# A change to a kernel

A Trainium2 kernel in raw Bass. Each change is traced through the code before it is run; then its result is given, and at the end why.

## The inputs

From the reference program:

~~~python
kernel_name = 'mk_conv_preact_d1_conv_nchw128_846b3b'
_drawn_inputs = setup_inputs
def setup_inputs(seed: int = 0):
    np.random.seed(seed)
    _w = jnp.asarray
    def _rec_inputs():
        import jax
        import jax.numpy as jnp
        _gk = jax.random.key(seed)
        x = -0.0001142 + 0.9999 * jax.random.normal(jax.random.fold_in(_gk, 1), (64, 128, 36, 100), jnp.float32)
        return x
    x = _rec_inputs()
    def _L0_conv_setup():
        import jax, jax.numpy as jnp
        import numpy as np
        B, C, H, W = (64, 128, 36, 100)
        KSZ = 9
        PAD = 4
        key = jax.random.key(seed)
        k1, k2 = jax.random.split(key, 2)
        x = jax.random.normal(k1, (B, C, H, W), dtype=jnp.float32)
        kernel = jax.random.normal(k2, (C, KSZ, 1, C), dtype=jnp.float32) * 0.02
        bias = jnp.zeros((C,), dtype=jnp.float32)
        return {'x': x, 'kernel': kernel, 'bias': bias}
    _L0_conv_all = _L0_conv_setup()
    _L0_conv_in = {k: v for k, v in _L0_conv_all.items() if k in ('kernel', 'bias', )}
    del _L0_conv_all
    return {
        "x": x,
        "L0_conv_kernel": _L0_conv_in["kernel"],
        "L0_conv_bias": _L0_conv_in["bias"],
    }
def setup_inputs(seed=0):
    import zlib
    import numpy as np
    out = dict(_drawn_inputs(seed))
    spreads = {'L0_conv_bias': (0.0, 0.1)}
    factors = {}
    for name, (base, spread) in spreads.items():
        noise = np.random.default_rng([zlib.crc32(name.encode()), seed]).standard_normal(out[name].shape)
        drawn = base * np.exp(spread * noise) if base else spread * noise
        out[name] = jnp.asarray(drawn.astype(out[name].dtype))
    for name, factor in factors.items():
        out[name] = (out[name] * factor).astype(out[name].dtype)
    return out
~~~

## The kernel

This version passes the check below. Parts that the changes do not touch are left out, as marked.

~~~python
import concourse.bass as bass
from concourse import mybir
from contextlib import ExitStack
def conv_scan_kernel(nc: bass.Bass, x: bass.AP, taps: bass.AP, bias: bass.AP, out: bass.AP):
    f32 = mybir.dt.float32
    ALU = mybir.AluOpType
    ACT = mybir.ActivationFunctionType
    IMAGES, C, H, W = x.shape
    TAPS = taps.shape[1]
    PAD = TAPS // 2
    NORM_GROUP = 4
    EPS = 1e-5
    CHAINS = (0, 1)
    G = 8
    GROUPS = IMAGES // (len(CHAINS) * G)
# ... lines 16 to 44 stand in the diff
        return (c * GROUPS + g) * G
    ctx = ExitStack()
    with ctx:
        def sb(name, shape, dt=f32):
            return ctx.enter_context(nc.sbuf_tensor(name, shape, dt))
        def sem(name):
            return ctx.enter_context(nc.semaphore(name))
# ... lines 52 to 65 stand in the diff
        bn = per_chain(lambda n: sb(n, [C, G, BN]), "bn")
        mean_var = per_chain(lambda n: sb(n, [C, G, 2]), "mean_var")
        minus_base = per_chain(lambda n: sb(n, [C, G]), "minus_base")
        sums = per_chain(lambda n: sb(n, [C, 2, 2, G]), "sums")
        sum_work = per_chain(lambda n: sb(n, [C, 5, G]), "sum_work")
        unused = sb("unused", [C, 2, HALF], mybir.dt.bfloat16)
        stat = per_chain(lambda n: sb(n, [C, 6, G]), "stat")
        norm = per_chain(lambda n: sb(n, [C, 2, 2, G]), "norm")
        group_mean = sb("group_mean", [C, C])
        warm = sb("warm", [C, 1])
# ... lines 76 to 87 stand in the diff
        x_loaded = [[sem(f"x_loaded{c}_{s}") for s in range(XS)] for c in CHAINS]
        x_stored = [[sem(f"x_stored{c}_{s}") for s in range(XS)] for c in CHAINS]
        stat_loaded = [sem(f"stat_loaded{s}") for s in range(SLOTS)]
        stat_taken = [sem(f"stat_taken{s}") for s in range(SLOTS)]
        mask_cleared = sem("mask_cleared")
# ... lines 93 to 114 stand in the diff
        stats_step = per_chain(sem, "stats_step")
        mean_in = per_chain(sem, "mean_in")
        mean_out = per_chain(sem, "mean_out")
        var_in = per_chain(sem, "var_in")
        var_out = per_chain(sem, "var_out")
        var_eps = per_chain(sem, "var_eps")
        root_ready = per_chain(sem, "root_ready")
        warmed = sem("warmed")
        block = ctx.enter_context(nc.Block())
        def x_row(c, n):
            k, r = divmod(n, R)
# ... lines 126 to 138 stand in the diff
            half_slot[c, g, j] = slot
            half_use[c, g, j] = uses[slot]
            uses[slot] += 1
        for c in CHAINS:
            for j in range(2 * G):
                place_half(c, 0, j, j % SLOTS)
        for g in range(1, GROUPS):
            for j in range(2 * G):
                for c in CHAINS:
                    place_half(c, g, j, 2 * c + j % 2)
        def summed(g):
            return range(0, G, 2) if g == 0 else range(G)
        def summed_before(g):
            return G // 2 + G * (g - 1) if g else 0
# ... lines 153 to 158 stand in the diff
                slot, use = half_slot[c, g, j], half_use[c, g, j]
                b, half = divmod(j, 2)
                if use:
                    sp.wait_ge(stat_taken[slot], use)
                sp.dma_start(
                    stat_in[:, slot, :],
                    x_view[:, first_image(c, g) + b, half * HALF:(half + 1) * HALF],
                ).then_inc(stat_loaded[slot], 16)
            def load(c, k):
                g, part = divmod(k, CHUNKS)
                if k >= XS:
                    sp.wait_ge(x_stored[c][k % XS], 16 * (k // XS))
                sp.dma_start(
                    xr[c][:, k % XS, :, :],
                    x_view[:, first_image(c, g):first_image(c, g) + G, part * R * W:(part + 1) * R * W],
                ).then_inc(x_loaded[c][k % XS], 16)
            def store(c, k):
                g, part = divmod(k, CHUNKS)
                sp.wait_ge(row_final[c], R * (k + 1))
                sp.dma_start(
                    out_view[:, first_image(c, g):first_image(c, g) + G, part * R * W:(part + 1) * R * W],
                    xr[c][:, k % XS, :, :],
                ).then_inc(x_stored[c][k % XS], 16)
            for j in range(SLOTS):
                load_half(0, 0, j)
            sp.dma_start(spare[:, 0:TAPS * C], taps.rearrange("c k one o -> c (k one o)")).then_inc(weights_loaded, 16)
            sp.dma_start(bias_col[:, :], bias.rearrange("(c one) -> c one", one=1)).then_inc(weights_loaded, 16)
# ... lines 186 to 190 left out
            load(0, 1)
            for j in range(2 * G):
                load_half(1, 0, j)
            load(1, 0)
            load(0, 2)
            load(1, 1)
            load(1, 2)
# ... lines 198 to 215 stand in the diff
        @block.gpsimd
        def _(pool):
            nc.gpsimd.memset(group_mean[:, :], 1.0 / NORM_GROUP).then_inc(mask_cleared, 1)
            blocks = group_mean[:, :].rearrange("p (a b) -> p a b", b=NORM_GROUP)
            pool.wait_ge(mask_cleared, 1)
            nc.gpsimd.affine_select(out=blocks, in_=blocks, compare_op=ALU.is_ge, fill=0.0, base=0,
                                    pattern=[[-NORM_GROUP, C // NORM_GROUP], [0, NORM_GROUP]],
                                    channel_multiplier=1).then_inc(mask_cleared, 1)
            pool.wait_ge(mask_cleared, 2)
            nc.gpsimd.affine_select(out=blocks, in_=blocks, compare_op=ALU.is_ge, fill=0.0,
# ... lines 226 to 255 stand in the diff
                                 start=True, stop=True).then_inc(mean_out[c], 1)
            def average_variances(c, g):
                pe.wait_ge(var_in[c], g + 1)
                nc.tensor.matmul(variance_ps, group_mean[:, :], stat[c][:, 1, :],
# ... lines 260 to 284 stand in the diff
                g = k // CHUNKS
                if first == 0:
                    act.wait_ge(x_loaded[c][k % XS], 16 * (k // XS + 1))
                    act.wait_ge(stats_step[c], STAT_STEPS * (g + 1))
# ... lines 289 to 305 stand in the diff
                slot, use = half_slot[c, g, j], half_use[c, g, j]
                if g and j == 0:
                    act.wait_ge(mean_in[c], g)
                act.wait_ge(stat_loaded[slot], 16 * (use + 1))
                if half == 0:
                    nc.scalar.activation(minus_base[c][:, b:b + 1], stat_in[:, slot, 0:1], ACT.Copy,
                                         scale=-1.0).then_inc(base_taken[c], 1)
                    act.wait_ge(base_taken[c], summed_before(g) + summed(g).index(b) + 1)
                if taken:
                    act.wait_ge(sum_taken, len(taken))
                nc.scalar.activation(unused[:, 0, :], stat_in[:, slot, :], ACT.Identity,
                                     bias=minus_base[c][:, b:b + 1],
                                     accum_out=sums[c][:, 0, half, b:b + 1]).then_inc(sum_taken, 1)
                if taken:
                    act.wait_ge(stat_taken[taken[-1][0]], taken[-1][1] + 1)
                nc.scalar.activation(unused[:, 1, :], stat_in[:, slot, :], ACT.Square,
                                     bias=minus_base[c][:, b:b + 1],
                                     accum_out=sums[c][:, 1, half, b:b + 1]).then_inc(stat_taken[slot], 1)
                taken.append((slot, use))
            def roots(c, g):
                act.wait_ge(var_eps[c], g + 1)
                nc.scalar.activation(stat[c][:, 3, :], stat[c][:, 2, :], ACT.Sqrt).then_inc(root_ready[c], 1)
            act.wait_ge(warmed, 1)
            nc.scalar.activation(warm[:, 0:1], warm[:, 0:1], ACT.Sqrt)
            for b in summed(0):
# ... lines 331 to 363 stand in the diff
                slot, use = half_slot[c, g, j], half_use[c, g, j]
                dve.wait_ge(stat_loaded[slot], 16 * (use + 1))
                for at in range(PIECES):
                    i = 6 * (half * PIECES + at)
                    last = nc.vector.bn_stats(bn[c][:, b, i:i + 6],
                                              stat_in[:, slot, at * PIECE:(at + 1) * PIECE])
                last.then_inc(stat_taken[slot], 1)
            def channel_stats(c, g):
# ... lines 372 to 375 left out
                images, count = summed(g), H * W
# ... lines 377 to 379 left out
                last = 2 * images[-1] + 1
                dve.wait_ge(stat_taken[half_slot[c, g, last]], half_use[c, g, last] + 1)
                nc.vector.tensor_tensor(total, sums[c][:, :, 0, of], sums[c][:, :, 1, of],
                                        ALU.add).then_inc(sums_step[c], 1)
                dve.wait_ge(sums_step[c], base + 1)
                nc.vector.tensor_scalar(mean, total[:, 0, :], 1.0 / count, None, ALU.mult).then_inc(sums_step[c], 1)
                dve.wait_ge(sums_step[c], base + 2)
                nc.vector.tensor_tensor(square, mean, mean, ALU.mult).then_inc(sums_step[c], 1)
                nc.vector.tensor_tensor(mean_var[c][:, of, 0], mean, minus_base[c][:, of], ALU.subtract)
                dve.wait_ge(sums_step[c], base + 3)
                nc.vector.scalar_tensor_tensor(mean_var[c][:, of, 1], total[:, 1, :], 1.0 / count, square,
                                               ALU.mult, ALU.subtract).then_inc(mean_in[c], 1)
            def group_variance(c, g):
                base = STAT_STEPS * g
                dve.wait_ge(mean_out[c], g + 1)
                nc.vector.tensor_tensor(stat[c][:, 4, :], mean_var[c][:, :, 0], mean_ps,
                                        ALU.subtract).then_inc(stats_step[c], 1)
                nc.vector.tensor_scalar(stat[c][:, 0, :], mean_ps, -1.0, None, ALU.mult)
                dve.wait_ge(stats_step[c], base + 1)
                nc.vector.tensor_tensor(stat[c][:, 5, :], stat[c][:, 4, :], stat[c][:, 4, :],
                                        ALU.mult).then_inc(stats_step[c], 1)
                dve.wait_ge(stats_step[c], base + 2)
                nc.vector.tensor_tensor(stat[c][:, 1, :], stat[c][:, 5, :], mean_var[c][:, :, 1],
                                        ALU.add).then_inc(var_in[c], 1)
            def variance_eps(c, g):
                dve.wait_ge(var_out[c], g + 1)
                nc.vector.tensor_scalar(stat[c][:, 2, :], variance_ps, EPS, None,
                                        ALU.add).then_inc(var_eps[c], 1)
            def scale_and_shift(c, g):
                base = STAT_STEPS * g
                scale, shift = norm[c][:, g % 2, 0, :], norm[c][:, g % 2, 1, :]
                dve.wait_ge(root_ready[c], g + 1)
                nc.vector.reciprocal(stat[c][:, 4, :], stat[c][:, 3, :]).then_inc(stats_step[c], 1)
                dve.wait_ge(stats_step[c], base + 3)
                nc.vector.tensor_tensor(stat[c][:, 5, :], stat[c][:, 4, :], stat[c][:, 4, :],
                                        ALU.mult).then_inc(stats_step[c], 1)
                dve.wait_ge(stats_step[c], base + 4)
                nc.vector.tensor_tensor(stat[c][:, 3, :], stat[c][:, 5, :], stat[c][:, 2, :],
                                        ALU.mult).then_inc(stats_step[c], 1)
                dve.wait_ge(stats_step[c], base + 5)
                nc.vector.tensor_scalar(stat[c][:, 5, :], stat[c][:, 3, :], -0.5, 1.5, ALU.mult,
                                        ALU.add).then_inc(stats_step[c], 1)
                dve.wait_ge(stats_step[c], base + 6)
                nc.vector.tensor_tensor(scale, stat[c][:, 4, :], stat[c][:, 5, :],
                                        ALU.mult).then_inc(stats_step[c], 1)
# ... lines 425 to 485 stand in the diff
                group_variance(c, g)
# ... lines 487 to 494 stand in the diff
                dve.wait_ge(weights_loaded, 32)
                nc.vector.tensor_tensor(outer, a0, a2, ALU.add).then_inc(weights_step, 1)
                nc.vector.scalar_tensor_tensor(mixed, a2, 4.0, a0, ALU.mult, ALU.add).then_inc(weights_step, 1)
                nc.vector.tensor_scalar(w[:, 0, :, :], a0, 0.5, None, ALU.mult)
# ... lines 499 to 505 stand in the diff
                nc.vector.tensor_scalar(w[:, 1, :, :], w[:, 1, :, :], 0.5, None, ALU.mult)
                nc.vector.tensor_scalar(w[:, 2, :, :], w[:, 2, :, :], 1.0 / 6.0, None, ALU.mult)
                nc.vector.tensor_scalar(w[:, 3, :, :], w[:, 3, :, :], -1.0 / 6.0, None,
                                        ALU.mult).then_inc(weights_step, 1)
            dve.wait_ge(pads_cleared, 1)
            taken = range(1, G, 2)
            for b in taken:
                for half in range(2):
# ... lines 514 to 536 stand in the diff
                    if r == MEANS:
                        group_variance(c, g + 1)
                    if r == VARIANCES:
# ... lines 540 to 545 stand in the diff
    from concourse import mybir
    from concourse.bass_utils import run_bass_kernel_spmd
    nc = bacc.Bacc("TRN2", target_bir_lowering=False, num_devices=1)
    arrays, args = {}, []
    for name, a in (("x", x), ("taps", L0_conv_kernel), ("bias", L0_conv_bias)):
        a = np.ascontiguousarray(a)
        arrays[f"in_{name}"] = a
# ... lines 553 to 557 left out
~~~

## The check

Each version is built for the chip and then run in the instruction-level simulator with its race detector on. The run must end, and the outputs must be finite and agree with the reference within bounds. A version can fail by a data race, a semaphore race, a deadlock, NaN or inf, wrong values, a read of memory that it has not written, or a refusal by the build. The simulator fills memory that was never written with NaN and refuses most reads of bytes that still belong to an earlier tile.

## Change 1, to the kernel above

~~~diff
--- before.py
+++ after.py
@@ -16,29 +16,31 @@
     STEPS = GROUPS * H
     M = 3
     BLOCKS = TAPS // M
-    U = -(-W // M)
-    N = G * U
-    V = U + BLOCKS - 1
-    Q = M * V
-    S = G * V
     STREAMS = 2 * M - 1
+    U = W // M + 1
+    K = U + BLOCKS - 1
+    S = G * K
+    PLANE = S + 2
     R = 3
     CHUNKS = H // R
     ALL_CHUNKS = GROUPS * CHUNKS
     XS, NS = 3, 2
-    NORM_AT = ((0, 4), (4, 8))
+    NORM_AT = (None, (0, 4), (4, 8))
     HALF = H // 2 * W
     PIECES = 4
     PIECE = HALF // PIECES
     SLOTS = 4
     BN = 2 * PIECES * 6
-    LEAD = 4
-    TURNS = ([(0, n) for n in range(LEAD)]
-             + [t for n in range(LEAD, STEPS) for t in ((0, n), (1, n - LEAD))]
-             + [(1, n) for n in range(STEPS - LEAD, STEPS)])
-    TAKE_FROM = LEAD + 2
-    TAKE_END = TAKE_FROM + 2 * G
-    AGGREGATE, MEANS, VARIANCES, SCALES = TAKE_END + 1, TAKE_END + 2, TAKE_END + 3, TAKE_END + 4
+    LEAD, TAKE_STEPS = 5, 4
+    def units(step):
+        return [(c, step - LEAD * c) for c in CHAINS if 0 <= step - LEAD * c < STEPS]
+    FIRST_TAKES = list(range(6, 15)) + list(range(16, 30, 2))
+    TAKES = (list(range(2, 7)) + list(range(8, 30, 2)), list(range(2, 26, 2)) + list(range(25, 29)))
+    AGGREGATE, MEANS, VARIANCES, SCALES = 30, 31, 32, 33
+    def taken_in(c, n):
+        g, r = divmod(n, H)
+        rows = TAKES[c] if g or c else FIRST_TAKES
+        return (g + 1, rows.index(r)) if g + 1 < GROUPS and r in rows else None
     x_view = x.rearrange("b c h w -> c b (h w)")
     out_view = out.rearrange("b c h w -> c b (h w)")
     def first_image(c, g):
@@ -52,14 +54,14 @@
         def per_chain(make, name):
             return [make(f"{name}{c}") for c in CHAINS]
         xr = per_chain(lambda n: sb(n, [C, XS, G, R * W]), "xr")
-        xn = per_chain(lambda n: sb(n, [C, NS, G, R * W]), "xn")
-        y = per_chain(lambda n: sb(n, [C, G, M * U]), "y")
-        q = per_chain(lambda n: sb(n, [C, Q * G + M]), "q")
+        xn = per_chain(lambda n: sb(n, [C, NS, R, M, S]), "xn")
+        positive = per_chain(lambda n: sb(n, [C, G, W]), "positive")
+        z = per_chain(lambda n: sb(n, [C, 6 * PLANE + 2]), "z")
         e = per_chain(lambda n: sb(n, [C, M, S]), "e")
-        f = per_chain(lambda n: sb(n, [C, M - 1, S]), "f")
-        streams = per_chain(lambda n: sb(n, [C, STREAMS - 1, S]), "streams")
-        plus_one = per_chain(lambda n: sb(n, [C, N]), "plus_one")
-        part = per_chain(lambda n: sb(n, [C, 4, N]), "part")
+        middle = per_chain(lambda n: sb(n, [C, 2, S]), "middle")
+        ends = per_chain(lambda n: sb(n, [C, 2, S]), "ends")
+        plus_one = per_chain(lambda n: sb(n, [C, G, U]), "plus_one")
+        part = per_chain(lambda n: sb(n, [C, 2, G, U]), "part")
         w = sb("w", [C, STREAMS, BLOCKS, C])
         bias_col = sb("bias_col", [C, 1])
         stat_in = sb("stat_in", [C, SLOTS, HALF])
@@ -76,12 +78,10 @@
         def bank(name):
             return ctx.enter_context(nc.psum_tensor(name, [C, 512], f32))
         one_ps = bank("one_ps")
-        minus_ps = per_chain(bank, "minus_ps")
-        two_ps = per_chain(bank, "two_ps")
-        ends_ps = ctx.enter_context(nc.psum_tensor("ends_ps", [C, 2, 512], f32))
-        stat_ps = bank("stat_ps")
-        mean_ps, variance_ps = stat_ps[:, 0:G], stat_ps[:, G:2 * G]
-        spare = xn[1][:, NS - 1, :, :].rearrange("p g n -> p (g n)")
+        minus_ps = bank("minus_ps")
+        y_ps = per_chain(lambda n: ctx.enter_context(nc.psum_tensor(n, [C, M, 512], f32)), "y_ps")
+        mean_ps, variance_ps = one_ps[:, 0:G], one_ps[:, G:2 * G]
+        spare = xn[1][:, NS - 1, :, :, :].rearrange("p r m n -> p (r m n)")
         w_raw = spare[:, 0:TAPS * C].rearrange("p (t j o) -> p j t o", t=BLOCKS, j=M)
         w_work = spare[:, TAPS * C:TAPS * C + 2 * BLOCKS * C].rearrange("p (i t o) -> p i t o", i=2, t=BLOCKS)
         weights_loaded = sem("weights_loaded")
@@ -93,22 +93,24 @@
         mask_ready = sem("mask_ready")
         pads_cleared = sem("pads_cleared")
         weights_step = sem("weights_step")
+        planes_written = sem("planes_written")
         one_done = per_chain(sem, "one_done")
         one_taken = per_chain(sem, "one_taken")
         minus_done = per_chain(sem, "minus_done")
-        two_done = per_chain(sem, "two_done")
         ends_done = per_chain(sem, "ends_done")
         part_ready = per_chain(sem, "part_ready")
+        y02_ready = per_chain(sem, "y02_ready")
         middle_ready = per_chain(sem, "middle_ready")
-        y_ready = per_chain(sem, "y_ready")
+        y1_ready = per_chain(sem, "y1_ready")
         q_ready = per_chain(sem, "q_ready")
         f_ready = per_chain(sem, "f_ready")
         e_ready = per_chain(sem, "e_ready")
-        plus_ready = per_chain(sem, "plus_ready")
-        minus_ready = per_chain(sem, "minus_ready")
+        e2_ready = per_chain(sem, "e2_ready")
         ends_ready = per_chain(sem, "ends_ready")
+        positive_ready = per_chain(sem, "positive_ready")
         row_final = per_chain(sem, "row_final")
         norm_ready = per_chain(sem, "norm_ready")
+        first_normalised = per_chain(sem, "first_normalised")
         base_taken = per_chain(sem, "base_taken")
         sum_taken = sem("sum_taken")
         sums_step = per_chain(sem, "sums_step")
@@ -126,13 +128,18 @@
             return xr[c][:, k % XS, :, r * W:(r + 1) * W]
         def xn_row(c, n):
             k, r = divmod(n, R)
-            return xn[c][:, k % NS, :, r * W:(r + 1) * W]
-        def sample(c, i):
-            return q[c][:, i:i + M * S].rearrange("p (s m) -> p m s", m=M)[:, 0, :]
-        def samples(c, i, count):
-            return q[c][:, i:i + M * S].rearrange("p (s m) -> p m s", m=M)[:, 0:count, :]
-        def outputs(c, phase):
-            return y[c][:, :, :].rearrange("p g (u m) -> p m (g u)", m=M)[:, phase, :]
+            return xn[c][:, k % NS, r, :, :]
+        D = (PLANE - 1, 2 * PLANE - 1, 0, PLANE, 2 * PLANE)
+        F2, F1 = 3 * PLANE, 4 * PLANE
+        def plane(c, at):
+            return z[c][:, at:at + S]
+        def planes(c, first, second):
+            apart = second - first
+            return z[c][:, first:first + 2 * apart].rearrange("p (i n) -> p i n", n=apart)[:, :, 0:S]
+        def planes3(c):
+            return z[c][:, 1:1 + M * PLANE].rearrange("p (m n) -> p m n", n=PLANE)[:, :, 0:S]
+        def by_image(a):
+            return a.rearrange("p (g k) -> p g k", k=K)
         half_slot, half_use = {}, {}
         uses = [0] * SLOTS
         def place_half(c, g, j, slot):
@@ -153,6 +160,15 @@
         STAT_STEPS = 8
         SUM_STEPS = 3
         WEIGHT_STEPS = 6
+        PADS = 2
+        def image_planes(c, k, b):
+            rows = xr[c][:, k % XS, b, :].rearrange("p (r w) -> p r w", w=W)
+            at = K * b
+            return (rows[:, :, 0:W:M],
+                    rows[:, :, 1:W].rearrange("p r (k m) -> p r m k", m=M)[:, :, 0:2, :],
+                    xn[c][:, k % NS, :, 0, at:at + U],
+                    xn[c][:, k % NS, :, 1:M, at:at + U - 1])
+        HELP = 5
         @block.sync
         def _(sp):
             def load_half(c, g, j):
@@ -198,18 +214,20 @@
             for c in CHAINS:
                 for j in range(2):
                     load_half(c, 1, j)
-            for c, n in TURNS:
-                g, r = divmod(n, H)
-                k, part = divmod(n, R)
-                if g + 1 < GROUPS and TAKE_FROM <= r < TAKE_END - 2:
-                    load_half(c, g + 1, r - TAKE_FROM + 2)
-                if g + 2 < GROUPS and r == TAKE_END:
-                    for j in range(2):
-                        load_half(c, g + 2, j)
-                if part == R - 2 and k >= 1 and k - 1 + XS < ALL_CHUNKS:
-                    load(c, k - 1 + XS)
-                if part == R - 1:
-                    store(c, k)
+            for step in range(STEPS + LEAD):
+                for c, n in units(step):
+                    g, r = divmod(n, H)
+                    k, part = divmod(n, R)
+                    taken = taken_in(c, n)
+                    if taken and taken[1] + 2 < 2 * G:
+                        load_half(c, taken[0], taken[1] + 2)
+                    if g + 2 < GROUPS and r == AGGREGATE:
+                        for j in range(2):
+                            load_half(c, g + 2, j)
+                    if part == R - 2 and k >= 1 and k - 1 + XS < ALL_CHUNKS:
+                        load(c, k - 1 + XS)
+                    if part == R - 1:
+                        store(c, k)
             for c in CHAINS:
                 for s in range(XS):
                     sp.wait_ge(x_stored[c][s], 16 * len(range(s, ALL_CHUNKS, XS)))
@@ -226,30 +244,50 @@
                                     base=NORM_GROUP - 1,
                                     pattern=[[NORM_GROUP, C // NORM_GROUP], [0, NORM_GROUP]],
                                     channel_multiplier=-1).then_inc(mask_ready, 1)
+            def final(c, n, gate, value):
+                pool.wait_ge(positive_ready[c], n + 1)
+                if gate:
+                    pool.wait_ge(gate, value)
+                nc.gpsimd.tensor_tensor(x_row(c, n), positive[c][:, :, :], x_row(c, n),
+                                        ALU.add).then_inc(row_final[c], 1)
+            for step in range(STEPS + LEAD):
+                pair = units(step)
+                for c, n in pair:
+                    other, row = pair[-1]
+                    if row + 1 >= STEPS:
+                        final(c, n, None, 0)
+                    elif c == 0:
+                        final(c, n, middle_ready[other], row + 2)
+                    else:
+                        final(c, n, ends_ready[other], row + 2)
         @block.tensor
         def _(pe):
             def products(bank, weight, moving, start=False, stop=False):
                 return nc.tensor.matmul(bank, weight, moving, start=start, stop=stop,
                                         skip_group_check=True)
-            def blocks_of(c, bank, i, stream):
-                by_image = stream.rearrange("p (g v) -> p g v", v=V)
+            def blocks_of(bank, i, stream, first, end, onto=False):
                 for t in range(BLOCKS):
-                    last = products(bank[:, 0:N], w[:, i, t, :], by_image[:, :, t:t + U],
-                                    t == 0, t == BLOCKS - 1)
+                    last = products(by_image(bank[:, 0:S])[:, :, 0:end - first], w[:, i, t, :],
+                                    by_image(stream)[:, :, t + first:t + end],
+                                    not onto and t == 0, t == BLOCKS - 1)
                 return last
-            def row(c, n, before):
-                pe.wait_ge(plus_ready[c], n + 1)
+            def middle_products(c, n, before):
+                pe.wait_ge(e_ready[c], n + 1)
+                if n:
+                    pe.wait_ge(positive_ready[c], n)
+                blocks_of(y_ps[c][:, 0, :], 3, e[c][:, 1, :], 0, U)
+                pe.wait_ge(middle_ready[c], n + 1)
                 if before:
                     pe.wait_ge(one_taken[before[0]], before[1] + 1)
-                blocks_of(c, one_ps, 1, streams[c][:, 1, :]).then_inc(one_done[c], 1)
-                pe.wait_ge(minus_ready[c], n + 1)
-                blocks_of(c, minus_ps[c], 2, streams[c][:, 2, :]).then_inc(minus_done[c], 1)
-                blocks_of(c, two_ps[c], 3, e[c][:, 1, :]).then_inc(two_done[c], 1)
+                blocks_of(one_ps, 1, middle[c][:, 0, :], 0, U).then_inc(one_done[c], 1)
+                if before:
+                    pe.wait_ge(part_ready[before[0]], 2 * before[1] + 2)
+                blocks_of(minus_ps, 2, middle[c][:, 1, :], 0, U).then_inc(minus_done[c], 1)
+            def end_products(c, n):
+                pe.wait_ge(y02_ready[c], n + 1)
                 pe.wait_ge(ends_ready[c], n + 1)
-                if before:
-                    pe.wait_ge(y_ready[before[0]], before[1] + 1)
-                blocks_of(c, ends_ps[:, 0, :], 0, streams[c][:, 0, :])
-                blocks_of(c, ends_ps[:, 1, :], 4, streams[c][:, 3, :]).then_inc(ends_done[c], 1)
+                blocks_of(y_ps[c][:, 2, :], 0, ends[c][:, 0, :], 1, U, onto=True)
+                blocks_of(y_ps[c][:, 1, :], 4, ends[c][:, 1, :], 0, U - 1, onto=True).then_inc(ends_done[c], 1)
             def average_means(c, g):
                 pe.wait_ge(mean_in[c], g + 1)
                 nc.tensor.matmul(mean_ps, group_mean[:, :], mean_var[c][:, :, 0],
@@ -260,25 +298,50 @@
                                  start=True, stop=True).then_inc(var_out[c], 1)
             def stay_warm(count):
                 for _ in range(count):
-                    products(stat_ps[:, 0:512], w[:, 0, 0, :], w[:, 0:2, 0:2, :], start=True, stop=True)
+                    products(one_ps[:, 0:512], w[:, 0, 0, :], w[:, 0:2, 0:2, :], start=True, stop=True)
+            pe.wait_ge(pads_cleared, 1)
+            for c in CHAINS:
+                for j in range(1, M):
+                    last = products(y_ps[c][:, j, :], z[c][:, 0:C], z[c][:, 0:512], start=True, stop=True)
+            last.then_inc(planes_written, 1)
             pe.wait_ge(mask_ready, 1)
             pe.wait_ge(weights_step, WEIGHT_STEPS)
             average_means(0, 0)
             average_variances(0, 0)
             pe.wait_ge(var_eps[0], 1)
             stay_warm(7)
+            def averages(pair, before):
+                for c, n in pair:
+                    g, r = divmod(n, H)
+                    if g + 1 < GROUPS and r in (MEANS, VARIANCES):
+                        pe.wait_ge(one_taken[before[0]], before[1] + 1)
+                        if r == MEANS:
+                            average_means(c, g + 1)
+                        else:
+                            average_variances(c, g + 1)
+            def averages_read(pair):
+                for c, n in pair:
+                    g, r = divmod(n, H)
+                    if g + 1 < GROUPS and r == MEANS:
+                        pe.wait_ge(var_in[c], g + 2)
+                    if g + 1 < GROUPS and r == VARIANCES:
+                        pe.wait_ge(var_eps[c], g + 2)
             before = None
-            for c, n in TURNS:
-                g, r = divmod(n, H)
-                if c == 1 and n == 0:
+            for step in range(STEPS + LEAD):
+                pair = units(step)
+                for c, n in pair:
+                    middle_products(c, n, before)
+                    before = (c, n)
+                averages(pair, before)
+                if step == TAKE_STEPS:
+                    pe.wait_ge(one_taken[0], step + 1)
                     average_means(1, 0)
                     average_variances(1, 0)
-                if g + 1 < GROUPS and r == MEANS:
-                    average_means(c, g + 1)
-                if g + 1 < GROUPS and r == VARIANCES:
-                    average_variances(c, g + 1)
-                row(c, n, before)
-                before = (c, n)
+                for c, n in pair:
+                    end_products(c, n)
+                averages_read(pair)
+                if step == TAKE_STEPS:
+                    pe.wait_ge(var_eps[1], 1)
         @block.scalar
         def _(act):
             def normalise(c, k, first, end):
@@ -289,17 +352,31 @@
                     if k >= NS:
                         act.wait_ge(q_ready[c], R * (k - NS + 1))
                 for b in range(first, end):
-                    last = nc.scalar.activation(xn[c][:, k % NS, b, :], xr[c][:, k % XS, b, :], ACT.Identity,
-                                                scale=norm[c][:, g % 2, 0, b:b + 1],
-                                                bias=norm[c][:, g % 2, 1, b:b + 1])
-                if end == G:
+                    x0, x12, xn0, xn12 = image_planes(c, k, b)
+                    scale, shift = norm[c][:, g % 2, 0, b:b + 1], norm[c][:, g % 2, 1, b:b + 1]
+                    nc.scalar.activation(xn0, x0, ACT.Identity, scale=scale, bias=shift)
+                    last = nc.scalar.activation(xn12, x12, ACT.Identity, scale=scale, bias=shift)
+                if end == G or k == 0:
                     last.then_inc(norm_ready[c], 1)
             def take_one(c, n):
                 act.wait_ge(one_done[c], n + 1)
                 if n:
                     act.wait_ge(part_ready[c], 2 * n)
-                nc.scalar.activation(plus_one[c][:, :], one_ps[:, 0:N], ACT.Identity,
+                nc.scalar.activation(plus_one[c][:, :, :], by_image(one_ps[:, 0:S])[:, :, 0:U], ACT.Identity,
                                      bias=bias_col[:, 0:1]).then_inc(one_taken[c], 1)
+            def positive_part(c, n):
+                if n + 1 < STEPS:
+                    act.wait_ge(q_ready[c], n + 2)
+                else:
+                    act.wait_ge(ends_done[c], n + 1)
+                    act.wait_ge(y1_ready[c], n + 1)
+                if n:
+                    act.wait_ge(row_final[c], n)
+                nc.scalar.activation(positive[c][:, :, 0:W:M], by_image(y_ps[c][:, 0, 0:S])[:, :, 0:U], ACT.Relu)
+                nc.scalar.activation(
+                    positive[c][:, :, 1:W].rearrange("p g (k m) -> p m g k", m=M)[:, 0:2, :, :],
+                    y_ps[c][:, 1:M, 0:S].rearrange("p m (g k) -> p m g k", k=K)[:, :, :, 0:U - 1],
+                    ACT.Relu).then_inc(positive_ready[c], 1)
             taken = []
             def take_sums(c, g, j):
                 b, half = divmod(j, 2)
@@ -331,33 +408,60 @@
                 for half in range(2):
                     take_sums(0, 0, 2 * b + half)
             roots(0, 0)
-            normalise(0, 0, 0, G)
+            act.wait_ge(pads_cleared, PADS)
+            normalise(0, 0, 0, HELP)
             act.wait_ge(weights_loaded, 32)
-            for t, (c, n) in enumerate(TURNS):
+            def normalise_next(c, n):
+                k, part = divmod(n, R)
+                if k + 1 < ALL_CHUNKS and NORM_AT[part]:
+                    normalise(c, k + 1, *NORM_AT[part])
+                    return True
+                return False
+            def roots_next(c, n):
                 g, r = divmod(n, H)
-                k, part = divmod(n, R)
-                if c == 1 and n == 0:
-                    roots(1, 0)
-                    act.wait_ge(weights_step, WEIGHT_STEPS)
-                    normalise(1, 0, 0, G)
-                take_one(c, n)
-                if k + 1 < ALL_CHUNKS and part < len(NORM_AT):
-                    normalise(c, k + 1, *NORM_AT[part])
-                if t < LEAD:
-                    for b in summed(0)[t * len(summed(0)) // LEAD:(t + 1) * len(summed(0)) // LEAD]:
-                        for half in range(2):
-                            take_sums(1, 0, 2 * b + half)
-                if g + 1 < GROUPS and TAKE_FROM <= r < TAKE_END:
-                    take_sums(c, g + 1, r - TAKE_FROM)
                 if g + 1 < GROUPS and r == SCALES:
                     roots(c, g + 1)
+            for step in range(STEPS + LEAD):
+                pair = units(step)
+                halves = [(c,) + taken_in(c, n) for c, n in pair if taken_in(c, n)]
+                if len(pair) == 1:
+                    c, n = pair[0]
+                    take_one(c, n)
+                    roots_next(c, n)
+                    if step < TAKE_STEPS:
+                        take_sums(1, 0, 4 * step)
+                    normalise_next(c, n)
+                    if halves:
+                        take_sums(*halves[0])
+                    positive_part(c, n)
+                    if step < TAKE_STEPS:
+                        take_sums(1, 0, 4 * step + 1)
+                    if step == TAKE_STEPS:
+                        roots(1, 0)
+                        normalise(1, 0, 0, HELP)
+                else:
+                    (_, n0), (_, n1) = pair
+                    take_one(0, n0)
+                    roots_next(0, n0)
+                    normalise_next(1, n1)
+                    take_one(1, n1)
+                    roots_next(1, n1)
+                    if not normalise_next(0, n0) and halves:
+                        take_sums(*halves.pop(0))
+                    positive_part(0, n0)
+                    for taken_half in halves:
+                        take_sums(*taken_half)
+                    positive_part(1, n1)
         @block.vector
         def _(dve):
             def clear(a):
                 return nc.vector.memset(a, 0.0)
             clear(warm[:, :]).then_inc(warmed, 1)
             for c in CHAINS:
-                last = clear(q[c][:, :])
+                clear(z[c][:, :])
+                clear(y_ps[c][:, 0, :])
+                for slot in range(NS - c):
+                    last = clear(xn[c][:, slot, :, :, :])
             last.then_inc(pads_cleared, 1)
             def take_pieces(c, g, j):
                 b, half = divmod(j, 2)
@@ -425,61 +529,51 @@
                 dve.wait_ge(stats_step[c], base + 7)
                 nc.vector.tensor_tensor(shift, stat[c][:, 0, :], scale, ALU.mult).then_inc(stats_step[c], 1)
             def take_middle(c, n):
-                t1, t2, a0, a2 = (part[c][:, i, :] for i in range(4))
-                one, minus, two = plus_one[c][:, :], minus_ps[c][:, 0:N], two_ps[c][:, 0:N]
+                one, minus = plus_one[c][:, :, :], by_image(minus_ps[:, 0:S])[:, :, 0:U]
+                t1, t2 = part[c][:, 0, :, :], part[c][:, 1, :, :]
+                y_0, y_1, y_2 = (by_image(y_ps[c][:, j, 0:S]) for j in range(M))
+                two = y_0[:, :, 0:U]
                 dve.wait_ge(one_taken[c], n + 1)
                 dve.wait_ge(minus_done[c], n + 1)
                 if n:
-                    dve.wait_ge(y_ready[c], n)
+                    dve.wait_ge(y1_ready[c], n)
                 nc.vector.tensor_tensor(t1, one, minus, ALU.add).then_inc(part_ready[c], 1)
                 nc.vector.tensor_tensor(t2, one, minus, ALU.subtract).then_inc(part_ready[c], 1)
-                dve.wait_ge(two_done[c], n + 1)
                 dve.wait_ge(part_ready[c], 2 * n + 1)
-                nc.vector.scalar_tensor_tensor(a2, two, 4.0, t1, ALU.mult, ALU.add)
-                nc.vector.tensor_tensor(a0, t1, two, ALU.add).then_inc(middle_ready[c], 1)
-                if n:
-                    dve.wait_ge(row_final[c], n)
-                    dve.wait_ge(q_ready[c], n + 1)
+                nc.vector.scalar_tensor_tensor(y_1[:, :, 0:U - 1], two[:, :, 0:U - 1], 4.0, t1[:, :, 0:U - 1],
+                                               ALU.mult, ALU.add)
+                nc.vector.tensor_tensor(y_2[:, :, 0:U - 1], t1[:, :, 1:U], two[:, :, 1:U],
+                                        ALU.add).then_inc(y02_ready[c], 1)
                 dve.wait_ge(part_ready[c], 2 * n + 2)
-                nc.vector.scalar_tensor_tensor(outputs(c, 1), two, 2.0, t2, ALU.mult, ALU.add)
-            def take_ends(c, n):
-                dve.wait_ge(ends_done[c], n + 1)
-                dve.wait_ge(middle_ready[c], n + 1)
-                y02 = y[c][:, :, :].rearrange("p g (u m) -> p m (g u)", m=M)[:, 0:M:2, :]
-                nc.vector.tensor_tensor(y02, part[c][:, 2:4, :], ends_ps[:, :, 0:N],
-                                        ALU.add).then_inc(y_ready[c], 1)
-            def final(c, n):
-                dve.wait_ge(y_ready[c], n + 1)
-                nc.vector.scalar_tensor_tensor(x_row(c, n), y[c][:, :, 0:W], 0.0, x_row(c, n), ALU.max,
-                                               ALU.add).then_inc(row_final[c], 1)
+                dve.wait_ge(y02_ready[c], n + 1)
+                nc.vector.scalar_tensor_tensor(two, two, 2.0, t2, ALU.mult, ALU.add).then_inc(y1_ready[c], 1)
             def input_row(c, n):
-                interior = q[c][:, 0:Q * G].rearrange("p (g t) -> p g t", t=Q)[:, :, PAD:PAD + W]
+                rows = planes3(c)
                 dve.wait_ge(norm_ready[c], n // R + 1)
                 if n:
-                    dve.wait_ge(e_ready[c], n)
-                    dve.wait_ge(plus_ready[c], n)
+                    dve.wait_ge(ends_ready[c], n)
                 if n % H == 0:
-                    nc.vector.tensor_copy(interior, xn_row(c, n)).then_inc(q_ready[c], 1)
+                    nc.vector.tensor_copy(rows, xn_row(c, n)).then_inc(q_ready[c], 1)
                 else:
-                    dve.wait_ge(y_ready[c], n)
-                    nc.vector.scalar_tensor_tensor(interior, y[c][:, :, 0:W], 0.0, xn_row(c, n),
+                    dve.wait_ge(ends_done[c], n)
+                    dve.wait_ge(y1_ready[c], n)
+                    nc.vector.scalar_tensor_tensor(rows, y_ps[c][:, :, 0:S], 0.0, xn_row(c, n),
                                                    ALU.max, ALU.add).then_inc(q_ready[c], 1)
-            def stream_rows(c, n):
-                if n:
-                    dve.wait_ge(minus_ready[c], n)
-                    dve.wait_ge(ends_ready[c], n)
+            def middle_streams(c, n):
                 dve.wait_ge(q_ready[c], n + 1)
-                nc.vector.tensor_tensor(f[c][:, :, :], samples(c, 1, 2), samples(c, 2, 2),
-                                        ALU.subtract).then_inc(f_ready[c], 1)
-                nc.vector.tensor_tensor(e[c][:, :, :], samples(c, 0, 3), samples(c, 2, 3),
+                nc.vector.tensor_tensor(e[c][:, 0:2, :], planes(c, D[0], D[1]), planes(c, D[2], D[3]),
                                         ALU.subtract).then_inc(e_ready[c], 1)
+                nc.vector.tensor_tensor(planes(c, F2, F1), plane(c, D[2])[:, None, :].to_broadcast([C, 2, S]),
+                                        planes(c, D[3], D[1]), ALU.subtract).then_inc(f_ready[c], 1)
                 dve.wait_ge(f_ready[c], n + 1)
-                nc.vector.scalar_tensor_tensor(streams[c][:, 1, :], sample(c, 1), 2.0, f[c][:, 1, :],
-                                               ALU.mult, ALU.add).then_inc(plus_ready[c], 1)
-                nc.vector.scalar_tensor_tensor(streams[c][:, 2, :], f[c][:, 0, :], 2.0, f[c][:, 1, :],
-                                               ALU.mult, ALU.subtract).then_inc(minus_ready[c], 1)
-                dve.wait_ge(e_ready[c], n + 1)
-                nc.vector.scalar_tensor_tensor(streams[c][:, 0:4:3, :], e[c][:, 0:2, :], 2.0, e[c][:, 1:3, :],
+                nc.vector.scalar_tensor_tensor(middle[c][:, :, :], planes(c, D[1], F1), 2.0,
+                                               plane(c, F2)[:, None, :].to_broadcast([C, 2, S]),
+                                               ALU.mult, ALU.add).then_inc(middle_ready[c], 1)
+            def end_streams(c, n):
+                nc.vector.tensor_tensor(e[c][:, 2, :], plane(c, D[2]), plane(c, D[4]),
+                                        ALU.subtract).then_inc(e2_ready[c], 1)
+                dve.wait_ge(e2_ready[c], n + 1)
+                nc.vector.scalar_tensor_tensor(ends[c][:, :, :], e[c][:, 0:2, :], 2.0, e[c][:, 1:3, :],
                                                ALU.mult, ALU.subtract).then_inc(ends_ready[c], 1)
             def all_statistics(c, g):
                 channel_stats(c, g)
@@ -487,8 +581,18 @@
                 variance_eps(c, g)
                 scale_and_shift(c, g)
             def first_row(c):
+                dve.wait_ge(x_loaded[c][0], 16)
+                dve.wait_ge(stats_step[c], STAT_STEPS)
+                for b in range(HELP, G):
+                    x0, x12, xn0, xn12 = image_planes(c, 0, b)
+                    scale, shift = norm[c][:, 0, 0, b:b + 1], norm[c][:, 0, 1, b:b + 1]
+                    nc.vector.tensor_scalar(xn0, x0, scale, shift, ALU.mult, ALU.add)
+                    last = nc.vector.tensor_scalar(xn12, x12, scale, shift, ALU.mult, ALU.add)
+                last.then_inc(first_normalised[c], 1)
+                dve.wait_ge(first_normalised[c], 1)
+                dve.wait_ge(planes_written, 1)
                 input_row(c, 0)
-                stream_rows(c, 0)
+                middle_streams(c, 0)
             def make_weights():
                 a0, a1, a2 = (w_raw[:, j, :, :] for j in range(M))
                 outer, mixed = w_work[:, 0, :, :], w_work[:, 1, :, :]
@@ -499,7 +603,7 @@
                 nc.vector.tensor_copy(w[:, 4, :, :], a2)
                 dve.wait_ge(weights_step, 2)
                 nc.vector.tensor_tensor(w[:, 1, :, :], outer, a1, ALU.add).then_inc(weights_step, 1)
-                nc.vector.tensor_tensor(w[:, 2, :, :], a1, outer, ALU.subtract).then_inc(weights_step, 1)
+                nc.vector.tensor_tensor(w[:, 2, :, :], outer, a1, ALU.subtract).then_inc(weights_step, 1)
                 nc.vector.scalar_tensor_tensor(w[:, 3, :, :], a1, 2.0, mixed, ALU.mult,
                                                ALU.add).then_inc(weights_step, 1)
                 dve.wait_ge(weights_step, 5)
@@ -514,23 +618,12 @@
                     take_pieces(0, 0, 2 * b + half)
                 if b == taken[0]:
                     make_weights()
+            last = clear(xn[1][:, NS - 1, :, :, :])
+            last.then_inc(pads_cleared, 1)
             all_statistics(0, 0)
             first_row(0)
-            for t, (c, n) in enumerate(TURNS):
+            def small_statistics(c, n):
                 g, r = divmod(n, H)
-                if c == 1 and n == 0:
-                    all_statistics(1, 0)
-                    first_row(1)
-                take_middle(c, n)
-                take_ends(c, n)
-                if n + 1 < STEPS:
-                    input_row(c, n + 1)
-                    stream_rows(c, n + 1)
-                final(c, n)
-                if t < LEAD:
-                    for b in taken[t * len(taken) // LEAD:(t + 1) * len(taken) // LEAD]:
-                        for half in range(2):
-                            take_pieces(1, 0, 2 * b + half)
                 if g + 1 < GROUPS:
                     if r == AGGREGATE:
                         channel_stats(c, g + 1)
@@ -540,6 +633,36 @@
                         variance_eps(c, g + 1)
                     if r == SCALES:
                         scale_and_shift(c, g + 1)
+            def next_row(c, n):
+                if n + 1 < STEPS:
+                    input_row(c, n + 1)
+                    middle_streams(c, n + 1)
+            for step in range(STEPS + LEAD):
+                pair = units(step)
+                if len(pair) == 1:
+                    c, n = pair[0]
+                    end_streams(c, n)
+                    if step < TAKE_STEPS:
+                        take_pieces(1, 0, 4 * step + 2)
+                    take_middle(c, n)
+                    small_statistics(c, n)
+                    if step < TAKE_STEPS:
+                        take_pieces(1, 0, 4 * step + 3)
+                    if step == TAKE_STEPS:
+                        all_statistics(1, 0)
+                    next_row(c, n)
+                    if step == TAKE_STEPS:
+                        first_row(1)
+                else:
+                    (_, n0), (_, n1) = pair
+                    take_middle(0, n0)
+                    end_streams(0, n0)
+                    end_streams(1, n1)
+                    take_middle(1, n1)
+                    small_statistics(0, n0)
+                    small_statistics(1, n1)
+                    next_row(0, n0)
+                    next_row(1, n1)
 def kernel(x, L0_conv_kernel, L0_conv_bias):
     import numpy as np
     import concourse.bacc as bacc
~~~

### Trace

1. The hunks in order.
   - Constants: `U` = 34, `K` = 36, `S` = 288, `PLANE` = 290, `LEAD, TAKE_STEPS = 5, 4`, `units(step)`, new take rows.
   - Buffers: `xn`, `positive`, `z`, `middle`, `ends`, `plus_one`, `part`.
   - PSUM: one `minus_ps`, `y_ps` of three banks per chain, the averages moved into `one_ps`.
   - Semaphores: `planes_written`, `y02_ready`, `y1_ready`, `e2_ready`, `positive_ready`, `first_normalised`.
   - Views `D`, `planes`, `planes3`, `image_planes`.
   - SP: the loop goes over `units`.
   - Pool: gains `final`.
   - PE: `middle_products`, `end_products`, averages, zero products.
   - ACT: plane-wise `normalise`, `positive_part`, new step order.
   - DVE: clears, `take_middle`, `input_row`, `middle_streams`, `end_streams`, `first_row`, sign of `w[:, 2]`, new step order.

2. Space. PSUM is 1 + 1 + 2·3 = 8 banks, exactly the eight that the Trainium skill's PSUM page gives. SBUF per partition: `xr` 57600, `xn` 41472, `positive` 6400, `z` 13936, `e` 6912, `middle` and `ends` 9216, `plus_one` and `part` 6528, `w` 7680, `stat_in` 28800, `bn` 3072, `unused` 7200, and about 3000 of small tensors. That is about 192000 bytes against roughly 208 KiB, so it fits.

3. Algebra of the planes. Plane 0 starts at `z[1]`, plane 1 at 291, plane 2 at 581. `D` = (289, 579, 0, 290, 580) reads columns 3s-5, 3s-4, 3s-3, 3s-2, 3s-1. The three phases are therefore outputs 3s-1, 3s, 3s+1. They land in bank 2 shifted by one (`t1[:, :, 1:U]`), bank 0 and bank 1. `middle` is 2·d1+d2-d3 and 2(d2-d1)+d2-d3. The second is the negative of the old minus stream, and `w[:, 2]` is now `outer - a1`, also negated, so the products agree.

4. Bounds and pads. `planes(c, D[1], F1)` slices 579 to 1741 of 1742. Pads of an image are columns 34 and 35 of plane 0 and 33 to 35 of planes 1 and 2. Nothing but zeros reaches them: `xn` is cleared, bank 0 is cleared by DVE, banks 1 and 2 receive products of the zero `z`. Those `start=True` products also set the written-bits over 512 columns, so `onto=True` adds to what DVE writes there. Finding: values hold here.

5. The spare region. `w_raw` and `w_work` take 1152 + 768 = 1920 of the 2592 elements in `xn[1]` slot 1. DVE clears that slot only after `make_weights`, and ACT has `act.wait_ge(pads_cleared, PADS)`. Closed.

6. Statistics takes. `FIRST_TAKES` has 9 + 7 = 16 rows, `TAKES[0]` 5 + 11 = 16, `TAKES[1]` 12 + 4 = 16. All end before row 30. For chain 1 group 0, steps 0 to 3 give halves 4s, 4s+1 to ACT and 4s+2, 4s+3 to DVE, which matches even and odd images. Closed.

7. First trips, step 0. DVE `first_row(0)` raises `q_ready[0]` to 1 and `middle_ready[0]` to 1. PE `middle_products(0,0)` runs. ACT `take_one` raises `one_taken`. DVE does `take_middle(0,0)`, then `next_row(0,0)` raises `q_ready[0]` to 2. ACT `positive_part(0,0)` waits `q_ready[0]` >= 2 and passes. In general step s of the single part ends with `q_ready[0]` = s + 2, and `positive_part(0, s)` waits for exactly that value. Steps 0 to 3 advance.

8. Step 4, where `step == TAKE_STEPS`. Does the chain 1 start-up fit between these waits? ACT's order in the single branch is `take_one(0,4)`, `roots_next`, `normalise_next(0,4)`, any half, `positive_part(c, n)`, and only then `roots(1, 0)` and `normalise(1, 0, 0, HELP)`. `positive_part(0,4)` takes the branch `if n + 1 < STEPS: act.wait_ge(q_ready[c], n + 2)`, so it needs `q_ready[0]` >= 6.

9. Who supplies the sixth increment? `q_ready[0]` has one from `first_row(0)` and four from `next_row(0, 0..3)`, hence 5 on entering step 4. The sixth is `input_row(0, 5)` inside `next_row(c, n)` at step 4. On DVE that stands after `if step == TAKE_STEPS: all_statistics(1, 0)`.

10. Can `all_statistics(1, 0)` finish first? Its parts are `channel_stats`, `group_variance`, `variance_eps`, `scale_and_shift`. PE supplies `mean_out[1]` and `var_out[1]` in its own step 4: it waits `one_taken[0]` >= 5, which `take_one(0,4)` gave, then runs `average_means(1, 0)` and `average_variances(1, 0)`. So DVE reaches `var_eps[1]` = 1. Then `scale_and_shift(1, 0)` has `dve.wait_ge(root_ready[c], g + 1)`, which needs `root_ready[1]` >= 1.

11. Who raises `root_ready[1]`? Only `roots`, by its `ACT.Sqrt` instruction. For chain 1 the first call is `roots(1, 0)`, behind `positive_part(0,4)` on ACT. `roots_next` is no alternative source: it calls for group g + 1 at row `SCALES` = 33 of its own chain. The ring is closed: ACT waits for `q_ready[0]` = 6, which DVE issues after `root_ready[1]` = 1, which ACT issues after its wait. The Trainium skill's architecture page gives each engine its own instruction stream, with semaphores joining them. Neither wait can be overtaken by later instructions on its own queue.

12. Does another engine break the ring? Pool `final(0,4)` waits `positive_ready[0]` >= 5, which also stands behind ACT. PE after the averages runs `end_products(0,4)`, then `pe.wait_ge(var_eps[1], 1)`, then `middle_products(0,5)`, which waits `e_ready[0]` >= 6 from DVE. SP issues loads and raises none of these semaphores. The ring stands.

13. Remaining place: the group boundary. `input_row(0,36)` copies `xn_row` without waiting `ends_done`, and `positive_part(0,35)` waits only `q_ready[0]` >= 37 and `row_final[0]` >= 35. ACT could then read banks 1 and 2 while PE's `end_products(0,35)` adds there; nothing printed orders them. It lies at step 35, past the ring of step 4.

14. Other WAR checks in the early steps close. `take_middle` writes banks 1 and 2 after `minus_done`, which on PE follows the wait for `positive_ready[c]` >= n. `end_streams` writes `ends` after `input_row` waited `ends_done`.

15. Weighing. The ring at step 4 holds on every schedule and comes before the unordered read at the group boundary. The forecast is that ACT and DVE stop in step 4, with `q_ready[0]` at 5 and `root_ready[1]` at 0, and the run never ends.

Verdict before the run: it deadlocks (chance of passing: 3 in 100).

### Result

The version deadlocked.

~~~text
DeadlockException: Deadlock detected!
simulate(): machine quiescent with 11 timeline(s) still parked — deadlock:
  Core 0: ACT waits for DVE, DVE waits for ACT.
  Core 0: ACT is stuck at I-8140 (EventSemaphore, just before kernel.py:375): q_ready0 (Sem142) is 5 and must be >= 6. DVE I-12792 (TensorScalarPtr, kernel.py:560) would add 1, but comes 8 instructions after I-12777, where DVE is stuck; 138 more instructions would add to it.
  Core 0: DVE is stuck at I-12777 (Reciprocal, kernel.py:516): root_ready1 (Sem178) is 0 and must be >= 1. ACT I-8144 (Activation, kernel.py:404) would add 1, but comes 3 instructions after I-8140, where ACT is stuck; 3 more instructions would add to it.
  Core 0: PL is stuck at I-710 (EventSemaphore, just before kernel.py:251): positive_ready0 (Sem152) is 4 and must be >= 5. ACT I-8142 (Activation, kernel.py:376) would add 1, but comes 2 instructions after I-8140, where ACT is stuck; 139 more instructions would add to it.
  Core 0: SP is stuck at I-133 (DMACopy, kernel.py:194): row_final0 (Sem15
~~~

## Trying a fix

Steps 8 to 11 found it: ACT I-8140 holds `q_ready0` at 5 of 6, DVE I-12777 holds `root_ready1` at 0 of 1. `roots(1, 0)` must precede `positive_part(0, 4)`. Step 13's unordered group-boundary read gets `ends_done` before `q_ready`; both are mended. The message's SP line is cut.

~~~diff
--- before.py
+++ after.py
@@ -434,9 +434,10 @@
                     if halves:
                         take_sums(*halves[0])
+                    if step == TAKE_STEPS:
+                        roots(1, 0)
                     positive_part(c, n)
                     if step < TAKE_STEPS:
                         take_sums(1, 0, 4 * step + 1)
                     if step == TAKE_STEPS:
-                        roots(1, 0)
                         normalise(1, 0, 0, HELP)
                 else:
@@ -553,9 +554,9 @@
                 if n:
                     dve.wait_ge(ends_ready[c], n)
+                    dve.wait_ge(ends_done[c], n)
+                    dve.wait_ge(y1_ready[c], n)
                 if n % H == 0:
                     nc.vector.tensor_copy(rows, xn_row(c, n)).then_inc(q_ready[c], 1)
                 else:
-                    dve.wait_ge(ends_done[c], n)
-                    dve.wait_ge(y1_ready[c], n)
                     nc.vector.scalar_tensor_tensor(rows, y_ps[c][:, :, 0:S], 0.0, xn_row(c, n),
                                                    ALU.max, ALU.add).then_inc(q_ready[c], 1)
~~~

`roots(1, 0)` needs only `var_eps[1]`, supplied by DVE and PE after `take_one(0, 4)`. DVE then reaches `next_row(0, 4)` and raises `q_ready[0]` to 6. `normalise(1, 0, 0, HELP)` still precedes the wait in `first_row(1)` that needs it. At rows 36, 72 and 108 the added waits rest on `end_products`, which PE issues without needing the new row. No count or space changes. The risk left is a fault beyond step 4 that the deadlock hid. Chance of passing: 77 in 100.

The patched version passed the check.

The run confirms that the patched version gets past the stop of step 4 and ends with right values in the simulator; it was not run on a chip. The `roots(1, 0)` move cures the ring and keeps the new schedule. The second hunk, proven by no run alone, closes step 13's gap with more order than needed: DVE's boundary copy now waits for `end_products`, though it reads nothing from PSUM. `positive_part` could take those waits instead.

## Why change 1 failed

The deciding rule is in the code: a stream must not meet a wait before its own instruction on which that wait's release depends. In the first kernel ACT called `roots(1, 0)` with no preceding wait for a DVE row that itself followed chain 1's statistics.

At a group boundary the rule is that `q_ready` vouches for `ends_done` only where DVE first waited for it or, directly or through other engines, for later products of PE.

A chip would likely hang as well (not run): the Trainium skill's page on debugging hangs lists an unsatisfiable set of semaphore waits as a cause.

The trace in hindsight. The forecast of the deadlock was right by the real cause. Steps 8 to 11 decided it, with the count in step 9 and the closing wait in steps 10 and 11. Step 12's Pool wait matches the message.

One number is false. Step 2 says "about 3000 of small tensors"; the printed shapes give 1928 bytes, so the total is about 190700. The space verdict stands.

Step 14 limits itself to the early steps, and there its sentence on `ends` holds. It does not extend to rows 36, 72 and 108 of the failing version, whose branch of `input_row` has no `ends_done` wait. There the `minus_done` wait in `take_middle(0, n0)`, which stands before both `end_streams` calls of the step, gives the order instead: PE issues those products after the previous step's `end_products` of both chains.

Step 13's second fault, at n = 35, was never reached in the failing run. The printed lines support it, and the patched version lacks it: `input_row` now waits for `ends_done` at the boundary rows too. No run shows that fault by itself.

To carry over. When a change makes one engine wait for another engine's increment, check at every step, the one-off start-up steps included, whether that increment is issued behind a wait that, directly or through other engines, only a later instruction of the first engine can satisfy.
